# TensorE warm-up block: half-array row-tiled matmuls added next to the identity transposes

A Trainium2 kernel in Tile, reviewed for correctness before it was run.

## The reference

~~~python
import numpy as np
import jax
import jax.numpy as jnp
def _softmax(x, axis=-1):
    return jax.nn.softmax(x, axis=axis)
def _gelu(x):
    return jax.nn.gelu(x, approximate=True)
def _silu(x):
    return jax.nn.silu(x)
def _sigmoid(x):
    return jax.nn.sigmoid(x)
def _layernorm(x, axis=-1, eps=1e-05):
    m = jnp.mean(x, axis=axis, keepdims=True)
    v = jnp.var(x, axis=axis, keepdims=True)
    return (x - m) / jnp.sqrt(v + eps)
def _scatter_add(tgt, idx, src, axis=0):
    return tgt.at[idx].add(src)
def _segment_sum(src, seg, n):
    return jax.ops.segment_sum(src, seg, n)
kernel_name = 'mk_seq_postln_d1_jaxref_r8_eced0c'
def setup_inputs(seed: int=0):
    np.random.seed(seed)
    _w = jnp.asarray
    def _L0_attn_setup():
        import jax, jax.numpy as jnp
        import numpy as np
        import math
        B, S, DM = (1, 256, 512)
        H, HKV, HD = (32, 8, 128)
        EPS = 1e-06
        NEG_INF = -1e+30
        def _alibi_slopes(n_heads: int) -> np.ndarray:
            start = 2 ** (-2 ** (-(math.log2(n_heads) - 3)))
            return np.array([start * start ** i for i in range(n_heads)], dtype=np.float32)
        def _rmsnorm(t, w):
            tf = t.astype(jnp.float32)
            inv = jax.lax.rsqrt(jnp.mean(tf * tf, axis=-1, keepdims=True) + EPS)
            return (tf * inv * w).astype(t.dtype)
        key = jax.random.key(seed)
        ks = jax.random.split(key, 5)
        std = 0.02
        return {'x': jax.random.normal(ks[0], (B, S, DM), dtype=jnp.float32), 'Wq': jax.random.normal(ks[1], (H * HD, DM), dtype=jnp.float32) * std, 'Wk': jax.random.normal(ks[2], (HKV * HD, DM), dtype=jnp.float32) * std, 'Wv': jax.random.normal(ks[3], (HKV * HD, DM), dtype=jnp.float32) * std, 'Wo': jax.random.normal(ks[4], (H * HD, DM), dtype=jnp.float32).T * (std / math.sqrt(2 * 32)), 'q_norm_w': jnp.ones((HD,), dtype=jnp.float32), 'k_norm_w': jnp.ones((HD,), dtype=jnp.float32)}
    _L0_attn_in = _L0_attn_setup()
    def _L0_ffn_setup():
        import jax, jax.numpy as jnp
        import numpy as np
        D_MODEL = 512
        D_FF = 1376
        def _dequant_linear(x, w_int, scale):
            return jnp.einsum('bsd,fd->bsf', x, w_int.astype(x.dtype)) * scale
        key = jax.random.key(seed)
        ks = jax.random.split(key, 7)
        x = jax.random.normal(ks[0], (2, 256, D_MODEL), dtype=jnp.float32)
        gate_w = jax.random.randint(ks[1], (D_FF, D_MODEL), -127, 127, dtype=jnp.int32)
        up_w = jax.random.randint(ks[2], (D_FF, D_MODEL), -127, 127, dtype=jnp.int32)
        down_w = jax.random.randint(ks[3], (D_MODEL, D_FF), -127, 127, dtype=jnp.int32)
        gate_s = jax.random.uniform(ks[4], (D_FF,), dtype=jnp.float32) * 0.01 + 0.001
        up_s = jax.random.uniform(ks[5], (D_FF,), dtype=jnp.float32) * 0.01 + 0.001
        down_s = jax.random.uniform(ks[6], (D_MODEL,), dtype=jnp.float32) * 0.01 + 0.001
        return {'x': x, 'gate_w': gate_w, 'gate_s': gate_s, 'up_w': up_w, 'up_s': up_s, 'down_w': down_w, 'down_s': down_s}
    _L0_ffn_in = _L0_ffn_setup()
    _d = {'L0_attn_x': _L0_attn_in['x'], 'L0_attn_Wq': _L0_attn_in['Wq'], 'L0_attn_Wk': _L0_attn_in['Wk'], 'L0_attn_Wv': _L0_attn_in['Wv'], 'L0_attn_Wo': _L0_attn_in['Wo'], 'L0_attn_q_norm_w': _L0_attn_in['q_norm_w'], 'L0_attn_k_norm_w': _L0_attn_in['k_norm_w'], 'L0_ffn_gate_w': _L0_ffn_in['gate_w'], 'L0_ffn_gate_s': _L0_ffn_in['gate_s'], 'L0_ffn_up_w': _L0_ffn_in['up_w'], 'L0_ffn_up_s': _L0_ffn_in['up_s'], 'L0_ffn_down_w': _L0_ffn_in['down_w'], 'L0_ffn_down_s': _L0_ffn_in['down_s']}
    _x0 = _d['L0_attn_x']
    _d['L0_attn_x'] = jax.random.normal(jax.random.fold_in(jax.random.key(seed), 1), (2, 512, 512), dtype=_x0.dtype)
    del _x0
    return _d
def reference(L0_attn_x, L0_attn_Wq, L0_attn_Wk, L0_attn_Wv, L0_attn_Wo, L0_attn_q_norm_w, L0_attn_k_norm_w, L0_ffn_gate_w, L0_ffn_gate_s, L0_ffn_up_w, L0_ffn_up_s, L0_ffn_down_w, L0_ffn_down_s):
    def _L0_attn_ref(x, Wq, Wk, Wv, Wo, q_norm_w, k_norm_w):
        import jax, jax.numpy as jnp
        import numpy as np
        import math
        B, S, DM = (1, 256, 512)
        H, HKV, HD = (32, 8, 128)
        EPS = 1e-06
        NEG_INF = -1e+30
        def _alibi_slopes(n_heads: int) -> np.ndarray:
            start = 2 ** (-2 ** (-(math.log2(n_heads) - 3)))
            return np.array([start * start ** i for i in range(n_heads)], dtype=np.float32)
        def _rmsnorm(t, w):
            tf = t.astype(jnp.float32)
            inv = jax.lax.rsqrt(jnp.mean(tf * tf, axis=-1, keepdims=True) + EPS)
            return (tf * inv * w).astype(t.dtype)
        b, s, _ = x.shape
        G = H // HKV
        q = (x @ Wq.T).reshape(b, s, H, HD).transpose(0, 2, 1, 3)
        k = (x @ Wk.T).reshape(b, s, HKV, HD).transpose(0, 2, 1, 3)
        v = (x @ Wv.T).reshape(b, s, HKV, HD).transpose(0, 2, 1, 3)
        q = _rmsnorm(q, q_norm_w)
        k = _rmsnorm(k, k_norm_w)
        qg = q.reshape(b, HKV, G, s, HD)
        scores = jnp.einsum('bkgqd,bksd->bkgqs', qg, k) / math.sqrt(HD)
        slopes = jnp.asarray(_alibi_slopes(H)).reshape(HKV, G)
        pos = jnp.arange(s, dtype=jnp.float32)
        rel = pos[None, :] - pos[:, None]
        bias = jnp.where(rel > 0, NEG_INF, slopes[:, :, None, None] * rel)
        attn = jax.nn.softmax(scores + bias[None], axis=-1)
        out = jnp.einsum('bkgqs,bksd->bkgqd', attn, v)
        out = out.reshape(b, H, s, HD).transpose(0, 2, 1, 3).reshape(b, s, H * HD)
        return out @ Wo.T
    def _L0_ffn_ref(x, gate_w, gate_s, up_w, up_s, down_w, down_s):
        import jax, jax.numpy as jnp
        import numpy as np
        D_MODEL = 512
        D_FF = 1376
        def _dequant_linear(x, w_int, scale):
            return jnp.einsum('bsd,fd->bsf', x, w_int.astype(x.dtype)) * scale
        gate = jax.nn.silu(_dequant_linear(x, gate_w, gate_s))
        up = _dequant_linear(x, up_w, up_s)
        h = gate * up
        return _dequant_linear(h, down_w, down_s)
    x = L0_attn_x
    x = _layernorm(x + _L0_attn_ref(x, L0_attn_Wq, L0_attn_Wk, L0_attn_Wv, L0_attn_Wo, L0_attn_q_norm_w, L0_attn_k_norm_w), axis=-1)
    x = _layernorm(x + _L0_ffn_ref(x, L0_ffn_gate_w, L0_ffn_gate_s, L0_ffn_up_w, L0_ffn_up_s, L0_ffn_down_w, L0_ffn_down_s), axis=-1)
    return x
_drawn_inputs = setup_inputs
def setup_inputs(seed=0):
    import zlib
    import numpy as np
    out = dict(_drawn_inputs(seed))
    spreads = {'L0_attn_q_norm_w': (1.0, 0.2), 'L0_attn_k_norm_w': (1.0, 0.2)}
    factors = {}
    for name, (base, spread) in spreads.items():
        noise = np.random.default_rng([zlib.crc32(name.encode()), seed]).standard_normal(out[name].shape)
        drawn = base * np.exp(spread * noise) if base else spread * noise
        out[name] = jnp.asarray(drawn.astype(out[name].dtype))
    for name, factor in factors.items():
        out[name] = (out[name] * factor).astype(out[name].dtype)
    return out
~~~

## The kernel before

This version passed the check below.

Parts that the change does not touch are left out, as marked.

~~~python
import math
from contextlib import ExitStack
import concourse.bass as bass
import concourse.tile as tile
from concourse import mybir
from concourse.bass import ts
from concourse.masks import make_identity
from concourse._compat import with_exitstack
F32 = mybir.dt.float32
I32 = mybir.dt.int32
AF = mybir.ActivationFunctionType
ALU = mybir.AluOpType
AX = mybir.AxisListType
ENG = mybir.EngineType
P = 128
B, S, DM = 2, 512, 512
H, HKV, HD = 32, 8, 128
G = H // HKV
DFF = 1376
T = B * S
NT = T // P
NTB = S // P
NK = DM // P
NF = -(-DFF // P)
FL = DFF - (NF - 1) * P
KF = (NF - 1) // 2
Q = 32
NQ = P // Q
W3 = 3 * HD
WO = DM // 2
NTH = S // 2
RMS_EPS = 1e-6
LN_EPS = 1e-5
NEG_INF = -1e30
MAX_INIT = 3e38
EARLY = 4
_START = 2 ** (-(2 ** (-(math.log2(H) - 3))))
SLOPES = [_START * _START**i for i in range(H)]
def pe(n):
    return max(0.14, n / 600)
TR = 0.107
# ... lines 42 to 49 left out
LAG = {"PE": 0.22, "DVE": 0.1, "ACT": 0.12, "POOL": 0.2, "SP": 0.1, "ACTQ": 0.1, "NONE": 0.0}
TABLE = 1.28
# ... lines 52 to 64 left out
class Work:
# ... lines 66 to 109 left out
    def emit(self):
# ... lines 111 to 129 left out
        while ready:
# ... lines 131 to 156 left out
            assert best is not None, "no work can start: " + ", ".join(
                b.name for o in ready for b in o["takes"]
            )
            _, o, e, c, s = best
            ready.remove(o)
            if e == "ACT" and o["table"] and o["table"] != table[0]:
                table[0] = o["table"]
                c += TABLE
            o["eng"] = e
            if e in ("SP", "ACTQ"):
                free[e] = s + 0.45
                dma = max(dma, s + 1.6) + c
                o["end"] = dma + 0.6
            elif e == "NONE":
                o["end"] = s
            else:
                free[e] = s + c
                o["end"] = s + c
            o["lag"] += LAG[e]
            for b in o["takes"]:
                if b.tile is not None:
                    continue
                b.ring.items.append(b)
                b.tile = b.ring.pool.tile(
                    b.ring.shape, b.ring.dtype, tag=b.ring.name, name=b.name, bufs=b.ring.bufs
                )
            o["fn"](e)
            emitted += 1
            for x in nexts[o["n"]]:
                left[x["n"]] -= 1
                if not left[x["n"]]:
                    x["at"] = at(x)
                    ready.append(x)
        assert emitted == len(ops)
@with_exitstack
def post_ln_block(
    ctx: ExitStack,
    tc: tile.TileContext,
    x: bass.AP,
    xt: bass.AP,
    wqt: bass.AP,
    wkt: bass.AP,
    wvt: bass.AP,
    wot: bass.AP,
    qnw: bass.AP,
    knw: bass.AP,
    gwt: bass.AP,
    gs: bass.AP,
    uwt: bass.AP,
    us: bass.AP,
    dwt: bass.AP,
    ds: bass.AP,
    out: bass.AP,
):
    nc = tc.nc
    PSUM = bass.MemoryType.PSUM
    ctx.enter_context(
        tc.manual_schedule(engines={ENG.PE, ENG.DVE, ENG.Activation, ENG.Pool, ENG.SP})
    )
    W = Work()
    vec = {"DVE": nc.vector, "POOL": nc.gpsimd}
    stages = {k: ctx.enter_context(ExitStack()) for k in ("all", "qkv", "att", "up", "down")}
    def open_pool(stage, name, bufs=1, side="left", space=None, **kw):
        if space is not None:
            kw["space"] = space
        return stages[stage].enter_context(tc.tile_pool(name=name, bufs=bufs, side=side, **kw))
    rings = {}
    def ring(stage, name, bufs, shape, dtype=F32, gate=None):
        r = Ring(name, bufs, shape, dtype, gate)
        rings.setdefault(stage, []).append(r)
        return r
    def fixed(ring_, name):
        return Buf(ring_, name)
    r_f = ring("psum", "f", 3, [P, S])
    r_sc = ring("psum", "sc", 2, [P, S])
    r_pt = ring("psum", "pt", 2, [P, S])
    r_po = ring("psum", "po", 1, [P, S])
    r_y = ring("all", "y", 1, [P, NT, DM])
    r_xT = ring("all", "xT", 2, [P, NK, S])
    r_sx = ring("all", "sx", 2, [P, 4, 2, S // 2])
    r_gs = ring("all", "gs", 1, [P, NF])
    r_us = ring("all", "us", 1, [P, NF])
    r_ds = ring("all", "ds", 1, [P, DM])
    r_qw = ring("all", "qw", 1, [P, 1])
    r_kw = ring("all", "kw", 1, [P, 1])
    r_id = ring("all", "ident", 1, [P, P])
    r_nh = ring("all", "nhalf", 1, [P, 2 * (G + 1)])
    r_ms = ring("all", "ms", 3, [P, 2, G + 1])
    r_inv = ring("all", "inv", 3, [P, 2, G + 1])
    r_nmax = ring("all", "nmax", 3, [P, NQ])
    r_den = ring("all", "den", 3, [P, NQ])
    r_rden = ring("all", "rden", 3, [P, NQ])
    r_stats = ring("all", "stats", 3, [P, 2, 6])
    r_mv = ring("all", "mv", 3, [P, 2])
    r_ve = ring("all", "ve", 3, [P, 1])
    r_rstd = ring("all", "rstd", 3, [P, 1])
    r_w = ring("qkv", "w", 2, [P, NK, 2, W3])
    r_tq = ring("qkv", "tq", 1, [P, 4, 2, W3])
    r_c = ring("qkv", "c", 2, [P, 2, 2, W3])
    r_sq = ring("qkv", "sq", 2, [P, 2, G + 1, HD])
    r_wo = ring("att", "wo", 2, [P, G, DM])
    r_to = ring("att", "to", 1, [P, 4, 2, WO])
    r_kT = ring("att", "kT", 3, [P, S])
    r_v = ring("att", "v", 3, [P, NTB, HD])
    r_qT = ring("att", "qT", 6, [P, NQ, G, Q])
    r_bias = ring("att", "bias", 2, [P, S])
    r_prT = ring("att", "prT", 5, [P, S])
    r_aT = ring("att", "aT", 2, [P, 2, G, P])
    r_so = ring("att", "so", 1, [P, 4, 2, P])
    r_rel = ring("att", "rel", 1, [P, S])
    r_pr = [ring("att", f"pr{i}", 1, [P, NQ, (i + 1) * P]) for i in range(NTB)]
    for stage, side in (("all", "left"), ("qkv", "left"), ("att", "right")):
        for r in rings[stage]:
            r.pool = open_pool(stage, f"p_{r.name}", r.bufs, side)
    for r in rings["psum"]:
        r.pool = open_pool("all", f"p_{r.name}", r.bufs, space=PSUM)
    y = fixed(r_y, "y")
    gs_sb, us_sb, ds_sb = fixed(r_gs, "gs_sb"), fixed(r_us, "us_sb"), fixed(r_ds, "ds_sb")
    qw, kw = fixed(r_qw, "qw"), fixed(r_kw, "kw")
    ident, nhalf, rel = fixed(r_id, "ident"), fixed(r_nh, "nhalf"), fixed(r_rel, "rel")
    xT = [Buf(r_xT, f"xT_{b}") for b in range(B)]
    sx = [Buf(r_sx, f"sx_{b}") for b in range(B)]
    pr_of = [Buf(r_pr[i], f"pr{i}") for i in range(NTB)]
    A = lambda buf: (buf, 0)
    units = [(g, b, i) for g in range(HKV - 2) for b in range(B) for i in range(NTB)]
    units += [(g, b, i) for b in range(B) for g in (HKV - 2, HKV - 1) for i in range(NTB)]
    pairs = units[::2]
    NP = len(pairs)
    NU = len(units)
    first_pair = {}
    for p, (g, b, i) in enumerate(pairs):
        first_pair.setdefault(g, p)
    def load(mb, prio, fn, writes, reads=(), queue="SP", after=()):
        engine = {"SP": nc.sync, "ACTQ": nc.scalar}[queue]
        W.add({queue: mb / 0.3}, prio, lambda e: fn(engine), reads, writes, after)
    w_qkv, w_o = {}, {}
    def load_qkv(g, prio):
        w = Buf(r_w, f"w_{g}")
        w_qkv[g] = w
        src = wqt[:, ts(g, G * HD)].rearrange("(kc p) (n c) -> p kc n c", p=P, n=2)
        for kc in range(NK):
            load(
                0.26,
                prio + 0.01 * kc,
                lambda q, kc=kc: q.dma_start(w[:, kc, :, : 2 * HD], src[:, kc]),
                [(w, ("q", kc))],
            )
            if g == 0:
                load_x(0, kc, 0, prio + 0.01 * kc, "ACTQ")
                for n, other in enumerate((wkt, wvt)):
                    load(
                        0.066,
                        prio + 0.01 * kc + 0.001,
                        lambda q, kc=kc, n=n, other=other: q.dma_start(
                            w[:, kc, n, 2 * HD :], other[ts(kc, P), ts(g, HD)]
                        ),
                        [(w, ("kv", n, kc))],
                        queue="ACTQ",
                    )
        if g > 0:
            for n, other in enumerate((wkt, wvt)):
                load(
                    0.26,
                    prio + 0.05,
                    lambda q, n=n, other=other: q.dma_start(
                        w[:, :, n, 2 * HD :],
                        other[:, ts(g, HD)].rearrange("(kc p) c -> p kc c", p=P),
                    ),
                    [(w, ("kv", n, kc)) for kc in range(NK)],
                )
    def load_x(b, kc, q, prio, queue="SP"):
        c0 = q * NTH
        load(
            0.13,
            prio,
            lambda e: e.dma_start(
                xT[b][:, kc, c0 : c0 + NTH], xt[ts(kc, P), b * S + c0 : b * S + c0 + NTH]
            ),
            [(xT[b], (kc, q))],
            queue=queue,
        )
    def w_keys(g, kcs, ns=(0, 1)):
        w = w_qkv[g]
        return [(w, ("q", kc)) for kc in kcs] + [(w, ("kv", n, kc)) for kc in kcs for n in ns]
    def load_o(g, prio):
        wo = Buf(r_wo, f"wo_{g}")
        w_o[g] = wo
        load(
            1.05,
            prio,
            lambda q: q.dma_start(wo.tile, wot[ts(g, G * HD), :].rearrange("(h p) c -> p h c", p=P)),
            [A(wo)],
        )
    def start(e):
        make_identity(nc, ident.tile)
        nc.gpsimd.memset(nhalf.tile, -0.5)
    W.add({"POOL": 0.7}, -9.0, start, (), [A(ident), A(nhalf)])
    def idle(e):
        for k in range(16):
            nc.tensor.transpose(warm[:, ts(k % 4, P)], ident.tile, ident.tile)
    warm = Buf(r_pt, "warm")
    W.add({"PE": 3.3}, -9.0, idle, [A(ident)], [A(warm)])
    load_qkv(0, -9.0)
    load(0.01, -8.9, lambda q: q.dma_start(qw.tile, qnw), [A(qw)])
    load(0.01, -8.9, lambda q: q.dma_start(kw.tile, knw), [A(kw)])
    W.add(
        {"DVE": 0.2},
        -5.0,
        lambda e: nc.vector.tensor_scalar_mul(qw.tile, qw.tile, 1.0 / math.sqrt(HD)),
        [A(qw)],
        [A(qw)],
    )
    for b, q in ((0, 1), (1, 0), (1, 1)):
        for kc in range(NK):
            load_x(b, kc, q, -8.6 + 0.05 * (2 * b + q))
    load_o(0, -8.4)
    load(
        2.1,
        -8.3,
        lambda q: q.dma_start(y.tile, x.rearrange("(t p) c -> p t c", p=P)),
        [(y, (t, n)) for t in range(NT) for n in range(2)],
    )
    def make_rel(h):
        nc.gpsimd.iota(
            rel[ts(h, Q), :],
            pattern=[[1, S]],
            base=-(S - Q),
            channel_multiplier=-1,
            allow_small_or_imprecise_dtypes=True,
        )
        nc.gpsimd.affine_select(
            out=rel[ts(h, Q), :],
            in_=rel[ts(h, Q), :],
            compare_op=ALU.is_ge,
            fill=NEG_INF,
            base=S - Q,
            pattern=[[-1, S]],
            channel_multiplier=1,
        )
    for h in range(G):
        W.add({"POOL": 1.2}, -4.0 + 0.1 * h, lambda e, h=h: make_rel(h), (), [(rel, h)])
    for i in range(NTB):
        W.add(
            {"DVE": 0.1 + 0.00085 * NQ * (i + 1) * P},
            -8.0 + i,
            lambda e, i=i: nc.vector.memset(pr_of[i].tile, 0.0),
            (),
            [(pr_of[i], a) for a in range(NQ)],
        )
    bias = {}
    def make_bias(g, prio):
        bg = Buf(r_bias, f"bias_{g}")
        bias[g] = bg
        for h in range(G):
            W.add(
                {"POOL": 0.65},
                prio,
                lambda e, h=h: nc.gpsimd.tensor_scalar(
                    bg[ts(h, Q), :], rel[ts(h, Q), :], SLOPES[g * G + h], 1.0, ALU.mult, ALU.mult
                ),
                [(rel, h)],
                [(bg, h)],
            )
    def rsqrt(dst, src, n, prio, dst_key, src_key):
        W.add(
            {"POOL": 0.4 + 0.157 * n},
            prio,
            lambda e: nc.gpsimd.tensor_tensor(
                dst(), src(), nhalf[:, :n], ALU.pow
            ),
            [src_key, A(nhalf)],
            [dst_key],
        )
    def tensor(n, prio, dst, a, b, alu, reads, writes, who=("DVE", "POOL"), sbuf=None, after=()):
        cost = {"DVE": dve(n, len(who) > 1 if sbuf is None else sbuf), "POOL": pool_tt(n)}
        W.add(
            {e: cost[e] for e in who},
            prio,
            lambda e: vec[e].tensor_tensor(dst(), a(), b(), alu),
            reads,
            writes,
            after,
        )
    def sums_a(n, prio, s, a, s_key, a_keys):
        add, sub = ALU.add, ALU.subtract
        k = a_keys
        f = lambda r, c: (lambda: a(r, c))
        g = lambda j: (lambda: s(j))
        tensor(n, prio, g(0), f(1, 0), f(1, 1), add, k(1, 0) + k(1, 1), [s_key(0)])
        tensor(n, prio, g(2), f(0, 0), f(1, 0), sub, k(0, 0) + k(1, 0), [s_key(2)])
        tensor(n, prio, g(1), g(0), f(0, 0), sub, [s_key(0)] + k(0, 0), [s_key(1)])
        tensor(n, prio, g(3), f(0, 1), g(1), sub, k(0, 1) + [s_key(1)], [s_key(3)])
    def sums_b(n, prio, t, b, t_key, b_keys, **kw):
        sub = ALU.subtract
        k = b_keys
        f = lambda r, c: (lambda: b(r, c))
        g = lambda j: (lambda: t(j))
        tensor(n, prio, g(0), f(0, 1), f(0, 0), sub, k(0, 1) + k(0, 0), [t_key(0)], **kw)
        tensor(n, prio, g(1), f(1, 1), g(0), sub, k(1, 1) + [t_key(0)], [t_key(1)], **kw)
        tensor(n, prio, g(2), f(1, 1), f(0, 1), sub, k(1, 1) + k(0, 1), [t_key(2)], **kw)
        tensor(n, prio, g(3), f(1, 0), g(1), sub, k(1, 0) + [t_key(1)], [t_key(3)], **kw)
    PLAN = [
        (1, "a", (0, 0), (0, 0), True),
        (2, "c", (0, 1), (1, 0), True),
        (6, "a", 1, 1, False),
        (7, "a", 2, 2, False),
        (4, "a", (1, 1), 3, False),
        (5, "b", 0, 0, True),
        (3, "b", 3, (1, 1), False),
    ]
    def seven(prio, a, b, rows, width, depth, name, done, homes=(r_f, r_f, r_f)):
        banks = {k: Buf(home, f"p{k}_{name}") for k, home in zip("abc", homes)}
        def product(which, k, fa, fb, fresh):
            bank = banks[k]
            def mm(e):
                for c in range(depth):
                    nc.tensor.matmul(
                        bank[:rows, :width],
                        lhsT=a(fa, c),
                        rhs=b(fb, c),
                        start=(fresh and c == 0),
                        stop=(c == depth - 1),
                        skip_group_check=True,
                    )
            reads = a.keys(fa) + b.keys(fb) + ([] if fresh else [A(bank)])
            W.add({"PE": depth * pe(width)}, prio, mm, reads, [A(bank)])
        for which, k, fa, fb, fresh in PLAN:
            product(which, k, fa, fb, fresh)
            done(which, banks[k])
    class Factor:
        def __init__(self, ap, keys):
            self.ap, self.keys = ap, keys
        def __call__(self, f, c):
            return self.ap(f, c)
    def sums_x(b, q, prio):
        def blocks(r, k):
            return xT[b].tile.rearrange("p kc (q r c) -> p kc q r c", q=2, r=2)[
                :, 2 * k : 2 * k + 2, q, r, :
            ]
        sums_a(
            2 * P,
            prio,
            lambda j: sx[b][:, j, :, q * P : (q + 1) * P],
            blocks,
            lambda j: (sx[b], (j, q)),
            lambda r, k: [(xT[b], (2 * k, q)), (xT[b], (2 * k + 1, q))],
        )
    t_q, t_o = {}, {}
    def sums_q(g, prio):
        t = Buf(r_tq, f"tq_{g}_{len(W.ops)}")
        t_q[g] = t
        w = w_qkv[g]
        sums_b(
            2 * W3,
            prio,
            lambda j: t[:, j],
            lambda r, n: w[:, 2 * r : 2 * r + 2, n, :],
            lambda j: (t, j),
            lambda r, n: w_keys(g, (2 * r, 2 * r + 1), (n,)),
        )
    def sums_o(g, prio):
        t = Buf(r_to, f"to_{g}_{len(W.ops)}")
        t_o[g] = t
        w = w_o[g]
        sums_b(
            2 * WO,
            prio,
            lambda j: t[:, j],
            lambda r, n: w[:, 2 * r : 2 * r + 2, n * WO : (n + 1) * WO],
            lambda j: (t, j),
            lambda r, n: [A(w)],
        )
    c_of, qTs, kTs, vs, prTs, aTs = {}, {}, {}, {}, {}, {}
    def copy_op(n, prio, dst, src, reads, writes, who=("ACT", "DVE")):
        def fn(e):
            if e == "ACT":
                nc.scalar.copy(dst(), src())
            else:
                vec[e].tensor_copy(dst(), src())
        cost = {"ACT": act(n), "DVE": dve(n), "POOL": 0.2 + 0.00095 * n}
        W.add({e: cost[e] for e in who}, prio, fn, reads, writes)
    def project_plain(p, prio):
        g, b, i = pairs[p]
        c = Buf(r_c, f"c_{p}")
        c_of[p] = c
        w = w_qkv[g]
        banks = {}
        for (r, n), rg in zip([(0, 0), (0, 1), (1, 0), (1, 1)], (r_f, r_f, r_f, r_po)):
            banks[r, n] = Buf(rg, f"pp_{r}_{n}")
        for kc in range(NK):
            for (r, n), bank in banks.items():
                def mm(e, r=r, n=n, kc=kc, bank=bank):
                    nc.tensor.matmul(
                        bank[:, :W3],
                        lhsT=xT[b][:, kc, ts(i + r, P)],
                        rhs=w[:, kc, n, :],
                        start=(kc == 0),
                        stop=(kc == NK - 1),
                    )
                reads = [(xT[b], (kc, i // 2))] + w_keys(g, (kc,), (n,)) + ([A(bank)] if kc else [])
                W.add({"PE": pe(W3)}, prio + 0.01 * kc, mm, reads, [A(bank)])
# ... lines 558 to 566 left out
    def project(p, prio):
# ... lines 568 to 581 left out
        def add(r, n, bank):
            tensor(
                W3,
                prio,
# ... lines 586 to 608 left out
        def a_ap(f, ch):
            if isinstance(f, tuple):
                return xT[b][:, 2 * f[1] + ch, ts(i + f[0], P)]
            return sx[b][:, f, ch, (i // 2) * P : (i // 2 + 1) * P]
        def a_keys(f):
# ... lines 614 to 625 left out
    def heads(p, prio):
# ... lines 627 to 670 left out
        for r in range(2):
            tensor(
                5 * HD,
                prio,
# ... lines 675 to 690 left out
        for r in range(2):
# ... lines 692 to 695 left out
            def transposes(e, r=r, pt=pt):
                for h, k in enumerate((0, 1, 3, 4)):
                    nc.tensor.transpose(pt[:, ts(h, P)], sq[:, r, k, :], ident.tile)
            W.add({"PE": 4 * TR}, prio + 0.4, transposes, [(sq, r), A(ident)], [A(pt)])
            def evict(e, pt=pt, qT=qT):
                src = pt.tile.rearrange("p (h a r) -> p a h r", h=G, a=NQ)
# ... lines 702 to 705 left out
            W.add(
                {"ACT": act(S, True), "DVE": dve(S) + 0.05},
                prio + 0.4,
                evict,
# ... lines 710 to 713 left out
        def transposes_k(e):
            for r in range(2):
                nc.tensor.transpose(ptk[:, ts(r, P)], sq[:, r, 2, :], ident.tile)
        W.add({"PE": 2 * TR}, prio + 0.4, transposes_k, [(sq, 0), (sq, 1), A(ident)], [A(ptk)])
        W.add(
            {"DVE": 0.48},
# ... lines 720 to 726 left out
    def scores(u, prio):
# ... lines 728 to 736 left out
        for a in range(NQ):
            w = i * P + (a + 1) * Q
            sc = Buf(r_sc, f"sc_{key}_{a}")
            W.add(
                {"PE": pe(w)},
                prio,
                lambda e, a=a, w=w, sc=sc: nc.tensor.matmul(
                    sc[:, :w], lhsT=qT[:, a, :, :], rhs=kT[:, :w], start=True, stop=True
                ),
                [A(qT)] + [(kT, j) for j in range(i + 1)],
# ... lines 747 to 797 left out
    def attend(u, prio):
# ... lines 799 to 802 left out
        for j in range(i + 1):
            pt, prT = Buf(r_pt, f"pt_{key}_{j}"), Buf(r_prT, f"prT_{key}_{j}")
            prTs[u, j] = prT
            def transposes(e, j=j, pt=pt):
                for a in range(NQ):
                    nc.tensor.transpose(pt[:, ts(a, P)], pr[:, a, ts(j, P)], ident.tile)
            W.add(
                {"PE": NQ * TR},
                prio,
                transposes,
                [(pr, a) for a in range(NQ)] + [A(ident)],
                [A(pt)],
            )
# ... lines 816 to 824 left out
        for j in range(i + 1):
            prT = prTs[u, j]
            W.add(
                {"PE": pe(S)},
                prio + 0.4,
                lambda e, j=j, prT=prT: nc.tensor.matmul(
                    po.tile, lhsT=v[:, j, :], rhs=prT.tile, start=(j == 0), stop=(j == i)
                ),
# ... lines 833 to 846 left out
    def accumulate(t, prio):
        def add(r, n, bank):
            cell = lambda: y[:, t + r, n * WO : (n + 1) * WO]
            key = (y, (t + r, n))
            tensor(
                WO, prio, cell, cell, lambda: bank[:, :WO], ALU.add, [A(bank), key], [key], ("DVE",)
            )
# ... lines 854 to 925 left out
    def norm1(t, prio):
# ... lines 927 to 932 left out
        def transposes(e):
            for kc in range(NK):
                nc.tensor.transpose(pt[:, ts(kc, P)], y[:, t, ts(kc, P)], ident.tile)
        W.add(
            {"PE": NK * TR}, prio, transposes, [(y, (t, 0)), (y, (t, 1)), A(ident)], [A(pt)]
        )
        copy_op(
            S,
            prio,
            lambda: xb[:, :, ts(i, P)],
            lambda: pt.tile.rearrange("p (kc c) -> p kc c", kc=NK),
            [A(pt)],
# ... lines 945 to 1048 left out
    def ffn_up(fc, b, weights, prio):
# ... lines 1050 to 1068 left out
        def add(n, bank):
            tensor(
                NTH,
                prio,
# ... lines 1073 to 1096 left out
        def finish():
            gcol, ucol = lambda: gs_sb[:fw, fc : fc + 1], lambda: us_sb[:fw, fc : fc + 1]
            gate = lambda: gu[:fw, 0:2, :].rearrange("p n c -> p (n c)")
            W.add(
                {"ACT": act(S, True)},
                prio,
                lambda e: nc.scalar.activation(sg[:fw, :], gate(), AF.Sigmoid, scale=gcol()),
# ... lines 1104 to 1155 left out
    for fc in range(NF):
# ... lines 1157 to 1167 left out
        )
        tensor(
            DM,
            base + 4.5 + fc,
# ... lines 1172 to 1177 left out
            ("DVE",),
            sbuf=True,
            after=pace,
        )
# ... lines 1182 to 1191 left out
    def ffn_down(t, prio):
# ... lines 1193 to 1198 left out
        sums_a(
            KF * P,
            prio - 0.5,
            lambda j: sh[:, j],
            lambda r, k: h[:, KF * k : KF * k + KF, ts(i + r, P)],
            lambda j: (sh, j),
            lambda r, k: for_half(k),
        )
        done, add = accumulate(t, prio)
        def a_ap(f, ch):
            if isinstance(f, tuple):
                return h[:, KF * f[1] + ch, ts(i + f[0], P)]
            return sh[:, f, ch, :]
        def a_keys(f):
# ... lines 1213 to 1221 left out
        for r in (0, 1):
            bank = Buf(r_pt, f"ps_{t + r}")
            W.add(
                {"PE": pe(DM)},
                prio,
                lambda e, r=r, bank=bank: nc.tensor.matmul(
                    bank.tile,
                    lhsT=h[:FL, NF - 1, ts(i + r, P)],
                    rhs=wd[:FL, NF - 1, :],
                    start=True,
                    stop=True,
                ),
                [(h, (NF - 1, q)), (wd, NF - 1)],
                [A(bank)],
            )
            keys = [(y, (t + r, 0)), (y, (t + r, 1))]
            tensor(
                DM,
                prio,
# ... lines 1241 to 1249 left out
        for r in (1, 0):
            o = Buf(r_o, f"o_{t + r}")
            layernorm(t + r, prio, lambda o=o: o.tile, [A(o)], f"b{t + r}")
            load(
                0.26,
                prio,
                lambda q, r=r, o=o: q.dma_start(out[ts(t + r, P), :], o.tile),
                (),
                [A(o)],
# ... lines 1259 to 1262 left out
def kernel(**inputs):
# ... lines 1264 to 1290 left out
    for name, v in laid_out.items():
        v = np.ascontiguousarray(v)
        arrays[f"in_{name}_dram"] = v
        args.append(
            nc.dram_tensor(
# ... lines 1296 to 1298 left out
    args.append(nc.dram_tensor("out_dram", (T, DM), F32, kind="ExternalOutput").ap())
# ... lines 1300 to 1304 left out
~~~

## The change

The warm-up block runs PE work on the identity tile while the first weights and activations are still loading. The change adds, after each of its 16 transposes, a plain fp32 matmul with a 64-row contraction. These matmuls alternate between the lower and upper half of the array, with a matching `tile_position`. They write the scratch PSUM tile `warm`, which nothing reads, so the block's numerical result is meant to stay the same.

~~~diff
--- before.py
+++ after.py
@@ -353,8 +353,9 @@
     W.add({"POOL": 0.7}, -9.0, start, (), [A(ident), A(nhalf)])
     def idle(e):
         for k in range(16):
             nc.tensor.transpose(warm[:, ts(k % 4, P)], ident.tile, ident.tile)
+            nc.tensor.matmul(warm[:, ts(k % 4, P)], lhsT=ident[(k%2)*64:(k%2)*64+64, :], rhs=ident[(k%2)*64:(k%2)*64+64,:], start=True, stop=True, tile_position=((k%2)*64,0))
     warm = Buf(r_pt, "warm")
     W.add({"PE": 3.3}, -9.0, idle, [A(ident)], [A(warm)])
     load_qkv(0, -9.0)
     load(0.01, -8.9, lambda q: q.dma_start(qw.tile, qnw), [A(qw)])
~~~

## The check

The check is the build for the chip, then a run in the instruction-level simulator with its race detector on. The run must end, and the outputs must be finite and agree with the reference within bounds. The ways it can end:

A. it passes
B. a data race: two accesses to the same memory (SBUF, PSUM or DRAM) that nothing orders, a PSUM bank conflict among them
C. a semaphore race: a wait that different increments can meet, or an increment or clear that is not ordered with a wait and can change what the wait sees
D. deadlock or hang: instructions wait on each other for ever, whether the build finds the cycle, the simulator stops, or the run times out
E. NaN or inf turns up in an output or on the way
F. wrong values: finite, but they differ from the reference by more than the check allows
G. a read of memory that was never written or still holds another tile's data, or an access out of bounds
H. the build refuses the kernel: no space, an operand or instruction that the hardware rules do not allow, or a check of the builder such as low-precision accumulation
I. the chip stops the program with an error

## The review, before the run

**Row tiles in one PSUM bank (least trusted).** `warm` is one `pt` buffer, `[P, S]` fp32, which is 512 × 4 = 2048 bytes per partition, exactly one bank. Even trips write it from array rows 0–63 and odd trips from rows 64–127.

The Trainium skill's PSUM page says that two TensorE writes from different row tiles of one tiling mode into one bank × quadrant collide. The danger would be matmul k at row 0 overlapping matmul k+1 at row 64.

The issue order is T0(full), M0(rows 0–63), T1(full), M1(rows 64–127), T2(full), and so on. Every pair of half-array matmuls has a 128-row transpose between them. That transpose needs both row halves, so it shares rows with the matmul before it and with the one after it. No two disjoint row tiles are ever neighbours in the PE stream. The skill's TensorE page also has MATMULs start and complete in program order. A detector that compared row positions pairwise and ignored the transpose between them could still complain, so this risk is not zero.

**Write after write.** T_k and M_k both write `warm[:, ts(k % 4, P)]`, and trip k+4 writes that slice again. All are on PE, in program order. The earlier version already wrote each slice four times this way.

**Accumulation state.** Every added matmul has `start=True, stop=True`, so no group stays open. A start clears the bits of the whole bank, but no partial sum lives there. `warm` has no reader. The bank's next tenant is ordered after the release of `warm`, and later `pt` users begin with transposes or with matmuls that start a new group.

**Operands and shapes.** `ident[(k%2)*64:(k%2)*64+64, :]` is [64, 128] on both sides, so K = 64, M = 128, N = 128. The output is [128, 128] fp32, 512 bytes inside one bank, which matches `warm[:, ts(k % 4, P)]`. Operands start at partition 0 or 64, equal to the row of `tile_position`. The output starts at partition 0, equal to column 0. This meets the rule that the tile position follows the operands' start partitions. Row 64 with 64 rows is aligned and ends at 128.

**Builder acceptance.** Only a position is passed and no tile size, so the builder must derive 64 × 128 from the operands. fp32 with row tiling is not used elsewhere in the visible code. Neither point is proved by a shown line, and a refusal here is the main alternative to passing. `Buf` indexing is already exercised by `rel[ts(h, Q), :]` and `nhalf[:, :n]`.

**Uninitialised reads.** `make_identity(nc, ident.tile)` fills all 128 partitions. `W.add(..., idle, [A(ident)], [A(warm)])` declares the read, so the new matmuls sit behind the same Pool-to-PE dependency as the transposes. Both halves are finite: zeros and ones.

**Scheduling and deadlock.** The new instructions are in the same `idle` function, so the emission order of all other work is unchanged. The `{"PE": 3.3}` estimate is now too low, but it only feeds the list scheduler's choice. Dependencies and semaphores come from the traced instructions, not from that number. No new tile, slot or cross-engine edge appears, so no cycle can form.

**Semaphores.** There are no manual increments or waits. Later PE instructions have higher ticks, which are assigned automatically.

**Numerics.** No value from `warm` reaches `y` or `out`. Outputs should match those of the passing version.

**Cost.** About 16 extra fp32 matmuls with N = 128, roughly 0.2 µs each by the file's own `pe(n)`, add a few microseconds of PE time near the start. That is harmless for correctness.

Chances: A 0.64, B 0.12, C 0.01, D 0.02, E 0.01, F 0.01, G 0.02, H 0.15, I 0.02.

Forecast: A

## The result

The version failed with a data race.

~~~text
PsumBankConflict: PSUM bank conflict (core 0): PE WRITE(warm_202) and the earlier PE WRITE(warm_202) both use PSUM bank 5, partitions 0-31, and nothing orders them: the earlier instruction is PE instruction #2 and engine PE is only synchronized with PE instructions through #0. PSUM collision: two Tensor Engine matmuls from different row tiles (stationary operands at SBUF partitions 0 and 64, tiling mode 64x128) write the same PSUM bank quadrant (partitions 0-127 and 0-127) without ordering. The PE array runs different row tiles of one tiling mode concurrently; on trn2 this is NRT error 1004 (PSUM_COLLISION) at 4 or more fp32 columns per matmul and silently wrong sums at 1-2 columns. Order the two with a semaphore wait, or put them on different banks. (neuron-cc's scheduler fences such pairs, in a pass concourse does not run; Tile serializes the accesses to each PSUM bank.)
Prior Instruction I-204 :  PE Matmult out=[dt.float32@warm_202_set:[[512, 128], [1, 128]]] in=[dt.float32@ident_182_set:[[128, 64], [1, 128]], dt.float32@ident_182_set:[[128, 64], [1, 128]]] start_tensor_calc=True stop_tensor_calc=True tile_size=(64, 128) tile_position=(0, 0) 
Current Instruction I-206 :  PE Matmult out=[dt.float32@warm_202_set+128:[[512, 128], [1, 128]]] in=[dt.float32@ident_182_set+8192:[[128, 64], [1, 128]], dt.float32@ident_182_set+8192:[[128, 64], [1, 128]]] start_tensor_calc=True stop_tensor_calc=True tile_size=(64, 128) tile_position=(64, 0) 
~~~

## Why

**The fault.** The added line writes one PSUM bank from two halves of the PE array in turn:

`nc.tensor.matmul(warm[:, ts(k % 4, P)], lhsT=ident[(k%2)*64:(k%2)*64+64, :], ..., tile_position=((k%2)*64,0))`

Even trips use array rows 0–63 and odd trips use rows 64–127. The target is always `warm = Buf(r_pt, "warm")`. Its ring is declared `ring("psum", "pt", 2, [P, S])`, so one tile is 512 fp32 columns, or 2048 bytes per partition. That is exactly one bank. `ts(k % 4, P)` picks a different column range inside that bank, never a different bank.

**How the message comes about.** In code order the PE stream begins: transpose of k = 0, matmul of k = 0, transpose of k = 1, matmul of k = 1. The tool's pair is I-204 and I-206, so one instruction number lies between them, which fits the transpose of the later trip.

I-204 writes `warm_202_set` at offset 0 with `tile_position=(0, 0)`. I-206 writes at offset 128 with `tile_position=(64, 0)`. These offsets fit a trip with k % 4 = 0 and the trip after it. The label "PE instruction #2" fits k = 0 if the first transpose is #1, but the base of that numbering is not shown.

Both outputs have 128 partitions, so they meet in every quadrant of bank 5. The disjoint columns 0–127 and 128–255 do not help, because the conflict is judged by bank and quadrant.

The tool then looks for an ordering and finds that "engine PE is only synchronized with PE instructions through #0". No wait stands between the two matmuls. To the tool, program order on one engine does not count as an ordering for different row tiles, and neither does the full-array transpose between them.

The message adds that "Tile serializes the accesses to each PSUM bank". In this run no such wait covered this pair. The kernel enters `tc.manual_schedule(...)` and both writes are on PE to one tile. Which of these, if either, explains the missing wait is not settled.

**Repair.** No repaired version is shown. The smallest one the evidence supports is to delete the added line. The version without it passed this check, and nothing reads `warm`, so no result is lost.

Two repairs would keep the half-array matmuls:

- Use one half on every trip, with `ident[0:64, :]` and `tile_position=(0, 0)`. No two row tiles then exist in the block (not run).
- Give odd trips a second buffer from `r_pt`, listed among the writes of the same `W.add`. Within the block each bank then sees half-array matmuls from one half only, which is the message's "put them on different banks". The ring has two slots, so it has room (not run).

Each would remove the conflicting pair itself rather than hide it from the checker.

**Unrelated lines.** The flags `start=True, stop=True` and the 3.3 cost estimate play no part in the reported conflict. The K = 64 slices do: they give the 64x128 tiling mode that the message names. The transposes alone passed before. The tool reports a matmul–matmul pair, not a transpose–matmul pair. Whether anything else would fail after this first error is not shown.

## On a chip

It is not settled for this exact stream: the Trainium skill's page "PSUM — Partial Sum Buffer" states that TensorE writes from different row tiles of one tiling mode into one bank and quadrant raise error 1004 at four or more fp32 columns, and each matmul here writes 128. Neither that page nor the tool message says whether a full-array transpose between the two keeps them apart on silicon. Nothing reads `warm`, so the harm, if any, would be the collision error rather than a wrong value in `out`.

## The review in hindsight

The review found the right place and called it least trusted, then chose A and gave B only 0.12. The step that went wrong is what it drew from "No two disjoint row tiles are ever neighbours in the PE stream." That sentence is true of the code, but the review took the transpose between two half-array matmuls to be a barrier, on the grounds that the transpose uses both row halves. No line of code and no skill page says that an instruction sharing rows keeps its two neighbours from overlapping.

The other support was that MATMULs "start and complete in program order". That does not mean one ends before the next begins. The skill's TensorE page shows row tiles starting about 4 ns apart while each is still running.

The PSUM rule the review cited leaves synchronisation to software. The question to put to the code was therefore which wait orders the matmul of k = 0 before the matmul of k = 1. `idle` is one function on one engine and contains none, and the message shows that none was added for this pair. The review did see that "A detector that compared row positions pairwise and ignored the transpose between them could still complain", but it did not follow that through.

The 0.15 on H was misplaced: the message shows the builder had derived `tile_size=(64, 128)` and accepted the operands.

## What to carry to other kernels

When a change adds `tile_position` with varying rows, list for each PSUM bank and quadrant which row tiles write it. Two different row tiles of one tiling mode that meet in one bank and quadrant need a wait or an explicit drain between them, or have to be moved to separate banks or quadrants or onto one row tile; disjoint columns are not enough. Do not count program order on TensorE, or a full-array instruction in between, as that ordering: the checker did not accept it here. Scratch outputs that nobody reads obey the same rule.
